# A change to a kernel

A Trainium2 kernel in Tile. Each change is traced through the code before it is run; then its result is given, and at the end why.

## The reference

~~~python
import numpy as np
import jax
import jax.numpy as jnp
def _softmax(x, axis=-1):
    return jax.nn.softmax(x, axis=axis)
def _gelu(x):
    return jax.nn.gelu(x, approximate=True)
def _silu(x):
    return jax.nn.silu(x)
def _sigmoid(x):
    return jax.nn.sigmoid(x)
def _layernorm(x, axis=-1, eps=1e-05):
    m = jnp.mean(x, axis=axis, keepdims=True)
    v = jnp.var(x, axis=axis, keepdims=True)
    return (x - m) / jnp.sqrt(v + eps)
def _scatter_add(tgt, idx, src, axis=0):
    return tgt.at[idx].add(src)
def _segment_sum(src, seg, n):
    return jax.ops.segment_sum(src, seg, n)
kernel_name = 'mk_seq_postln_d1_jaxref_r4_66ff6c'
def setup_inputs(seed: int=0):
    np.random.seed(seed)
    _w = jnp.asarray
    def _L0_attn_setup():
        import jax, jax.numpy as jnp
        import numpy as np
        HID = 512
        H = 16
        QLR = 384
        KVLR = 128
        DN = 128
        DR = 64
        DV = 128
        DQ = DN + DR
        B = 2
        S = 512
        THETA = 10000.0
        EPS = 1e-06
        def rms_norm(x, w, eps=EPS):
            x32 = x.astype(jnp.float32)
            var = jnp.mean(x32 * x32, axis=-1, keepdims=True)
            return (w * (x32 * jax.lax.rsqrt(var + eps))).astype(x.dtype)
        def rotate_half(x):
            x1, x2 = jnp.split(x, 2, axis=-1)
            return jnp.concatenate((-x2, x1), axis=-1)
        def rope_tables(seq_len, dim, base=THETA):
            inv_freq = 1.0 / base ** (jnp.arange(0, dim, 2, dtype=jnp.float32) / dim)
            t = jnp.arange(seq_len, dtype=jnp.float32)
            freqs = jnp.outer(t, inv_freq)
            emb = jnp.concatenate((freqs, freqs), -1)
            return (jnp.cos(emb), jnp.sin(emb))
        key = jax.random.key(seed)
        ks = jax.random.split(key, 8)
        sd = lambda fan_in: 1.0 / np.sqrt(fan_in)
        return {'hidden_states': jax.random.normal(ks[0], (B, S, HID), jnp.float32), 'w_qa': jax.random.normal(ks[1], (QLR, HID), jnp.float32) * sd(HID), 'q_a_ln_w': jnp.ones((QLR,), jnp.float32), 'w_qb': jax.random.normal(ks[2], (H * DQ, QLR), jnp.float32) * sd(QLR), 'w_kva': jax.random.normal(ks[3], (KVLR + DR, HID), jnp.float32) * sd(HID), 'kv_a_ln_w': jnp.ones((KVLR,), jnp.float32), 'w_kvb': jax.random.normal(ks[4], (H * (DN + DV), KVLR), jnp.float32) * sd(KVLR), 'w_o': jax.random.normal(ks[5], (HID, H * DV), jnp.float32) * sd(H * DV)}
    _L0_attn_in = _L0_attn_setup()
    def _L0_ffn_setup():
        import jax, jax.numpy as jnp
        import numpy as np
        key = jax.random.key(seed)
        k1, k2, k3, k4 = jax.random.split(key, 4)
        B, S, D_IN, D_OUT = (4, 1024, 512, 512)
        x = jax.random.normal(k1, (B, S, D_IN), dtype=jnp.float32)
        weight = jax.random.normal(k2, (D_OUT, D_IN), dtype=jnp.float32) * 0.02
        scale_weight = jax.random.uniform(k3, (D_OUT,), dtype=jnp.float32, minval=0.5, maxval=1.5)
        bias = jax.random.normal(k4, (D_OUT,), dtype=jnp.float32) * 0.02
        return {'x': x, 'weight': weight, 'scale_weight': scale_weight, 'bias': bias}
    _L0_ffn_in = _L0_ffn_setup()
    _d = {'L0_attn_hidden_states': _L0_attn_in['hidden_states'], 'L0_attn_w_qa': _L0_attn_in['w_qa'], 'L0_attn_q_a_ln_w': _L0_attn_in['q_a_ln_w'], 'L0_attn_w_qb': _L0_attn_in['w_qb'], 'L0_attn_w_kva': _L0_attn_in['w_kva'], 'L0_attn_kv_a_ln_w': _L0_attn_in['kv_a_ln_w'], 'L0_attn_w_kvb': _L0_attn_in['w_kvb'], 'L0_attn_w_o': _L0_attn_in['w_o'], 'L0_ffn_weight': _L0_ffn_in['weight'], 'L0_ffn_scale_weight': _L0_ffn_in['scale_weight'], 'L0_ffn_bias': _L0_ffn_in['bias']}
    _x0 = _d['L0_attn_hidden_states']
    _d['L0_attn_hidden_states'] = jax.random.normal(jax.random.fold_in(jax.random.key(seed), 1), (1, 2048, 512), dtype=_x0.dtype)
    del _x0
    return _d
def reference(L0_attn_hidden_states, L0_attn_w_qa, L0_attn_q_a_ln_w, L0_attn_w_qb, L0_attn_w_kva, L0_attn_kv_a_ln_w, L0_attn_w_kvb, L0_attn_w_o, L0_ffn_weight, L0_ffn_scale_weight, L0_ffn_bias):
    def _L0_attn_ref(hidden_states, w_qa, q_a_ln_w, w_qb, w_kva, kv_a_ln_w, w_kvb, w_o):
        import jax, jax.numpy as jnp
        import numpy as np
        HID = 512
        H = 16
        QLR = 384
        KVLR = 128
        DN = 128
        DR = 64
        DV = 128
        DQ = DN + DR
        B = 2
        S = 512
        THETA = 10000.0
        EPS = 1e-06
        def rms_norm(x, w, eps=EPS):
            x32 = x.astype(jnp.float32)
            var = jnp.mean(x32 * x32, axis=-1, keepdims=True)
            return (w * (x32 * jax.lax.rsqrt(var + eps))).astype(x.dtype)
        def rotate_half(x):
            x1, x2 = jnp.split(x, 2, axis=-1)
            return jnp.concatenate((-x2, x1), axis=-1)
        def rope_tables(seq_len, dim, base=THETA):
            inv_freq = 1.0 / base ** (jnp.arange(0, dim, 2, dtype=jnp.float32) / dim)
            t = jnp.arange(seq_len, dtype=jnp.float32)
            freqs = jnp.outer(t, inv_freq)
            emb = jnp.concatenate((freqs, freqs), -1)
            return (jnp.cos(emb), jnp.sin(emb))
        b, s, _ = hidden_states.shape
        scale = DQ ** (-0.5)
        cos, sin = rope_tables(s, DR)
        cq = rms_norm(hidden_states @ w_qa.T, q_a_ln_w)
        q = (cq @ w_qb.T).reshape(b, s, H, DQ).transpose(0, 2, 1, 3)
        q_nope, q_pe = (q[..., :DN], q[..., DN:])
        q_pe = q_pe * cos + rotate_half(q_pe) * sin
        ckv = hidden_states @ w_kva.T
        k_pe = ckv[..., KVLR:].reshape(b, s, 1, DR).transpose(0, 2, 1, 3)
        k_pe = k_pe * cos + rotate_half(k_pe) * sin
        ckv_l = rms_norm(ckv[..., :KVLR], kv_a_ln_w)
        kv = (ckv_l @ w_kvb.T).reshape(b, s, H, DN + DV).transpose(0, 2, 1, 3)
        k_nope, v = (kv[..., :DN], kv[..., DN:])
        q_full = jnp.concatenate([q_nope, q_pe], axis=-1)
        k_full = jnp.concatenate([k_nope, jnp.broadcast_to(k_pe, (b, H, s, DR))], axis=-1)
        scores = jnp.einsum('bhqd,bhkd->bhqk', q_full, k_full) * scale
        causal = jnp.triu(jnp.ones((s, s), dtype=bool), k=1)
        scores = jnp.where(causal, -jnp.inf, scores)
        attn = jax.nn.softmax(scores.astype(jnp.float32), axis=-1).astype(q_full.dtype)
        out = jnp.einsum('bhqk,bhkd->bhqd', attn, v)
        out = out.transpose(0, 2, 1, 3).reshape(b, s, H * DV)
        return out @ w_o.T
    def _L0_ffn_ref(x, weight, scale_weight, bias):
        import jax, jax.numpy as jnp
        import numpy as np
        w = weight * scale_weight[:, None]
        out = jnp.einsum('bsi,oi->bso', x, w) + bias
        return out
    x = L0_attn_hidden_states
    x = _layernorm(x + _L0_attn_ref(x, L0_attn_w_qa, L0_attn_q_a_ln_w, L0_attn_w_qb, L0_attn_w_kva, L0_attn_kv_a_ln_w, L0_attn_w_kvb, L0_attn_w_o), axis=-1)
    x = _layernorm(x + _L0_ffn_ref(x, L0_ffn_weight, L0_ffn_scale_weight, L0_ffn_bias), axis=-1)
    return x
_drawn_inputs = setup_inputs
def setup_inputs(seed=0):
    import zlib
    import numpy as np
    out = dict(_drawn_inputs(seed))
    spreads = {'L0_attn_q_a_ln_w': (1.0, 0.6), 'L0_attn_kv_a_ln_w': (1.0, 0.2)}
    factors = {'L0_ffn_bias': 3.389}
    for name, (base, spread) in spreads.items():
        noise = np.random.default_rng([zlib.crc32(name.encode()), seed]).standard_normal(out[name].shape)
        drawn = base * np.exp(spread * noise) if base else spread * noise
        out[name] = jnp.asarray(drawn.astype(out[name].dtype))
    for name, factor in factors.items():
        out[name] = (out[name] * factor).astype(out[name].dtype)
    return out
~~~

## The kernel

This version passes the check below.

~~~python
import math
from contextlib import ExitStack
import concourse.bass as bass
import concourse.tile as tile
from concourse import mybir
from concourse._compat import with_exitstack
from concourse.masks import make_identity
F16 = mybir.dt.float16
BF16 = mybir.dt.bfloat16
F32 = mybir.dt.float32
F32R = mybir.dt.float32r
AF = mybir.ActivationFunctionType
ALU = mybir.AluOpType
AX = mybir.AxisListType
PSUM = bass.MemoryType.PSUM
DRAM = bass.MemoryType.DRAM
P = 128
S = 2048
HID = 512
H = 16
LT = 3
KT = 4
NB = 4
QB = 512
NPAIR = H // 2
SM_SCALE = 192 ** -0.5
V_UP = 1024.0
P_UP = 16384.0
NEG = -1.0e30
def chunks(nk):
    if nk <= 512:
        return [[(0, max(nk, 256))]]
    if nk <= 1024:
        return [[(0, nk // 2), (nk // 2, nk // 2)]]
    if nk == 1152:
        return [[(0, 384), (384, 384)], [(768, 384)]]
    r = nk - 1024
    if r <= 512:
        return [[(0, 512), (512, 512)], [(1024, r)]]
    return [[(0, 512), (512, 512)], [(1024, r // 2), (1024 + r // 2, r // 2)]]
@with_exitstack
def mla_block(ctx: ExitStack, tc: tile.TileContext, a, out):
    nc = tc.nc
    dram = ctx.enter_context(tc.tile_pool(name="dram", bufs=1, space=DRAM))
    const = ctx.enter_context(tc.tile_pool(name="const", bufs=1))
    small = ctx.enter_context(tc.tile_pool(name="small", bufs=6))
    def move(queue, dst, src):
        queue.dma_start(dst.bitcast(F32), src.bitcast(F32))
    def split(ps, h, l, scale=None):
        if scale is None:
            nc.scalar.activation(h, ps, AF.Copy)
            nc.vector.tensor_tensor(l, ps, h.bitcast(F32), ALU.subtract)
        else:
            nc.scalar.activation(h, ps, AF.Copy, scale=scale)
            nc.vector.scalar_tensor_tensor(l, ps, scale, h.bitcast(F32), ALU.mult, ALU.subtract)
    cq_d = [dram.tile([P, 2, LT, QB], F32R, name=f"cq_d{b}") for b in range(NB)]
    wq_d = [dram.tile([P, 2, LT, 512], F32R, name=f"wq_d{g}") for g in range(4)]
    wpe_d = [dram.tile([P, 2, LT, 256], F32R, name=f"wpe_d{g}") for g in range(4)]
    wvo_d = [dram.tile([P, 2, 2, HID], F32R, name=f"wvo_d{p}") for p in range(NPAIR)]
    pe_d = [dram.tile([2, 2, P, QB], F32R, name=f"pe_d{g}") for g in range(2)]
    ot_d = [[dram.tile([P, 4, 256], F32, name=f"ot_d{b}_{p}") for p in range(NPAIR)] for b in range(NB)]
    ident = const.tile([P, P], F32, name="ident")
    make_identity(nc, ident)
    identb = const.tile([P, P], BF16, name="identb")
    nc.vector.tensor_copy(identb, ident)
    maskb = const.tile([P, P], BF16, name="maskb")
    nc.gpsimd.dma_start(maskb, a["mask"])
    ones = const.tile([P, 1], F32, name="ones")
    nhalf = const.tile([P, 4], F32, name="nhalf")
    nc.vector.memset(nhalf, -0.5)
    nc.scalar.activation(ones, nhalf[:, 0:1], AF.Copy, scale=-2.0)
    qln = const.tile([P, LT], F32, name="qln")
    nc.scalar.dma_start(qln, a["qln"])
    kvln = const.tile([P, 1], F32, name="kvln")
    nc.scalar.dma_start(kvln, a["kvln"])
    kvln_o = const.tile([P, 1], F32, name="kvln_o")
    nc.vector.tensor_scalar_mul(kvln_o, kvln, 1.0 / (V_UP * P_UP))
    rq = const.tile([P, S // P], F32, name="rq")
    ctx_kv = ctx.enter_context(ExitStack())
    kv = ctx_kv.enter_context(tc.tile_pool(name="kv", bufs=1))
    Kn = kv.tile([P, 2, S], F32R, name="Kn")
    Kp = kv.tile([P, 2, S], F32R, name="Kp")
    V = [kv.tile([P, 2, 4, P], F16, name=f"V{b}") for b in range(NB)]
    blk = ctx.enter_context(tc.tile_pool(name="blk", bufs=2, side="right"))
    ctx_p = ctx.enter_context(ExitStack())
    prj = ctx_p.enter_context(tc.tile_pool(name="prj", bufs=1, side="right"))
    psum = {}
    ctx_a = ctx.enter_context(ExitStack())
    psum["m"] = ctx_a.enter_context(tc.tile_pool(name="ps_m0", bufs=4, space=PSUM, side="right"))
    psum["s"] = ctx_a.enter_context(tc.tile_pool(name="ps_s0", bufs=2, space=PSUM))
    blk0 = ctx_a.enter_context(tc.tile_pool(name="blk0", bufs=2))
    pa = ctx_a.enter_context(tc.tile_pool(name="pa", bufs=1))
    pa2 = ctx_a.enter_context(tc.tile_pool(name="pa2", bufs=2))
    def split_tile(raw, n, name, step):
        h = pa.tile([P, KT, n], F32R, name=f"{name}_h")
        l = pa.tile([P, KT, n], F32R, name=f"{name}_l")
        for i in range(0, KT, step):
            split(raw[:, i : i + step], h[:, i : i + step], l[:, i : i + step])
        return h, l
    def weights_q(g, direct=None):
        if direct is None:
            wk = pa.tile([P, 4, P], F32, tag="wk", name=f"wk{g}")
            nc.scalar.dma_start(wk, a["wk"][:, 4 * g : 4 * g + 4])
        else:
            wk = direct[2]
        for lt in range(LT):
            sc = qln[:, lt : lt + 1]
            if direct is None:
                raw = pa2.tile([P, 256], F32, tag="wraw", name=f"rpe{g}_{lt}", bufs=3)
                nc.scalar.dma_start(raw, a["wpe"][:, lt, g])
            else:
                raw = direct[4][:, lt]
            if direct is None:
                to = pa2.tile([P, 2, 256], F32R, tag="st", name=f"wpst{g}_{lt}")
            else:
                to = direct[1][:, :, lt]
            split(raw, to[:, 0], to[:, 1], sc)
            move(nc.sync, wpe_d[g][:, :, lt], to)
        for lt in range(LT):
            sc = qln[:, lt : lt + 1]
            if direct is None:
                raw = pa2.tile([P, 4, P], F32, tag="wraw", name=f"wqb{g}_{lt}", bufs=3)
                nc.scalar.dma_start(raw, a["wqb"][g, :, lt])
            else:
                raw = direct[3][:, lt]
            ps = psum["m"].tile([P, 512], F32, tag="m", name=f"ps_wq{g}_{lt}")
            for j in range(4):
                nc.tensor.matmul(ps[:, j * P : (j + 1) * P], raw[:, j, :], wk[:, j, :], start=True, stop=True)
            st = pa2.tile([P, 2, 512], F32R, tag="st", name=f"wst{g}_{lt}")
            if direct is None:
                split(ps, st[:, 0], st[:, 1], sc)
                move(nc.sync, wq_d[g][:, :, lt], st)
            else:
                to = direct[0][:, :, lt]
                split(ps[:, :256], to[:, 0], to[:, 1], sc)
                split(ps[:, 256:], st[:, 0, 256:], st[:, 1, 256:], sc)
                move(nc.sync, wq_d[g][:, :, lt, :256], to)
                move(nc.sync, wq_d[g][:, :, lt, 256:], st[:, :, 256:])
            yield
    def weights_o(h, raw=None, pool=None):
        if raw is None:
            raw = load_o(h, pa, pa2, 3)
        wv, wo = raw
        ps = psum["m"].tile([P, 512], F32, tag="m", name=f"ps_wo{h}")
        nc.tensor.matmul(ps, wv, wo, start=True, stop=True)
        st = (pool or pa2).tile([P, 2, HID], F32R, tag="st", name=f"wost{h}", bufs=1 if pool else None)
        split(ps, st[:, 0], st[:, 1], kvln_o)
        move(nc.gpsimd if pool else nc.sync, wvo_d[h // 2][:, :, h % 2], st)
        yield
    def load_o(h, pool, pool2, bufs):
        wv = pool.tile([P, P], F32, tag="wv", name=f"wv{h}")
        wo = pool2.tile([P, HID], F32, tag="wraw", name=f"wo{h}", bufs=bufs)
        for t, k in ((wv, "wv"), (wo, "wo")):
            (nc.sync if pool is pa else nc.gpsimd).dma_start(t, a[k][:, h])
        return wv, wo
    def weights_later(pool):
        raw = None
        for h in range(H - 16, H + 1):
            nxt = load_o(h, pool, pool, 2) if h < H else None
            if raw:
                yield from weights_o(h - 1, raw, pool)
            raw = nxt
    def rsqrt(dst, ms, n, eps):
        t = small.tile([P, 4], F32, tag="rs", name="rs_t")
        nc.gpsimd.tensor_scalar_add(t[:, :n], ms, eps)
        nc.gpsimd.tensor_tensor(dst, t[:, :n], nhalf[:, :n], ALU.pow)
    def project_x(hb, wkv, wqa, direct=None, raws=None):
        b, o = hb // 2, (hb % 2) * 256
        half = slice(o, o + 256)
        xh = pa2.tile([P, KT, 256], F32R, tag="xh", name=f"xh{hb}")
        xl = pa2.tile([P, KT, 256], F32R, tag="xl", name=f"xl{hb}")
        for kt in range(0, KT, 2):
            if raws is None:
                xr = pa2.tile([P, 2, 256], F32, tag="wraw", name=f"xr{hb}_{kt}", bufs=3)
                nc.scalar.dma_start(xr, a["xT"][hb, :, kt : kt + 2])
            else:
                xr = raws[:, kt : kt + 2]
            split(xr, xh[:, kt : kt + 2], xl[:, kt : kt + 2])
        csk = pa.tile([P, 2, 2, 64], F32, tag="csk", name=f"csk{hb}")
        nc.scalar.dma_start(csk, a["csk"][hb])
        yield
        flip = []
        for i in range(2):
            ps = psum["m"].tile([P, 512], F32, tag="m", name=f"ps_kv{hb}_{i}")
            cols = slice(i * P, (i + 1) * P)
            n = 0
            for kt in range(KT):
                for x_, w_ in ((xh, wkv[0]), (xh, wkv[1]), (xl, wkv[0])):
                    nc.tensor.matmul(ps[:, :256], x_[:, kt, cols], w_[:, kt, :], start=n == 0, stop=n == 11)
                    n += 1
            junk = pa2.tile([P, P], F32, tag="junk", name="junk")
            ms = small.tile([P, 1], F32, tag="ms", name="ms")
            nc.scalar.activation(junk, ps[:, :P], AF.Square, scale=P ** -0.5, accum_out=ms)
            rot = pa2.tile([P, 2, 64], F32, tag="rot", name="rot")
            nc.vector.tensor_tensor(
                rot, ps[:, P:256].rearrange("p (a d) -> p a d", a=2), csk[:, i], ALU.mult
            )
            rk = small.tile([P, 2], F32, tag="rk", name="rk")
            rsqrt(rk[:, 0:1], ms, 1, 1e-6)
            nk = pa2.tile([P, P], F32, tag="nk", name="nk")
            nc.vector.tensor_scalar(nk, ps[:, :P], rk[:, 0:1], None, ALU.mult)
            kp = pa2.tile([P, 2, 64], F32, tag="kp", name="kp")
            for d in range(2):
                nc.gpsimd.tensor_tensor(kp[:, d, :], rot[:, 0, :], rot[:, 1, :], ALU.add)
            t = 2 * (hb % 2) + i
            vh, vl = V[b][:, 0, t, :], V[b][:, 1, t, :]
            nc.scalar.activation(vh, nk, AF.Copy, scale=V_UP)
            nc.vector.scalar_tensor_tensor(vl, nk, V_UP, vh, ALU.mult, ALU.subtract)
            flip.append((nk, kp))
            if i:
                query_norms()
            yield
        acc = pa2.tile([P, 256], F32, tag="acc", name=f"acc{hb}")
        for lt in range(LT):
            ps = psum["m"].tile([P, 512], F32, tag="m", name=f"ps_cq{hb}_{lt}")
            n = 0
            for kt in range(KT):
                for w_, x_ in ((wqa[0], xh), (wqa[0], xl), (wqa[1], xh)):
                    nc.tensor.matmul(
                        ps[:, :256], w_[:, kt, lt * P : (lt + 1) * P], x_[:, kt, :], start=n == 0, stop=n == 11
                    )
                    n += 1
            if direct is None:
                st = pa2.tile([P, 2, 256], F32R, tag="st", name=f"cqst{hb}_{lt}")
                split(ps[:, :256], st[:, 0], st[:, 1])
                move(nc.sync, cq_d[b][:, :, lt, half], st)
            else:
                split(ps[:, :256], direct[:, 0, lt, half], direct[:, 1, lt, half])
            sq = pa2.tile([P, 256], F32, tag="sq", name=f"sq{hb}_{lt}") if lt else acc
            nc.scalar.activation(sq, ps[:, :256], AF.Square, scale=(LT * P) ** -0.5)
            if lt:
                nc.gpsimd.tensor_tensor(acc, acc, sq, ALU.add)
            if lt == 1:
                pt = psum["m"].tile([P, 2, 2, P], F32, tag="m", name=f"ps_kt{hb}")
                for i, (nk, kp) in enumerate(flip):
                    nc.tensor.transpose(pt[:, 0, i, :], nk, ident)
                    nc.tensor.transpose(pt[:, 1, i, :], kp.rearrange("p a d -> p (a d)"), ident)
                cols = slice(hb * 256, (hb + 1) * 256)
                for k_, K in ((0, Kn), (1, Kp)):
                    split(pt[:, k_].rearrange("p a c -> p (a c)"), K[:, 0, cols], K[:, 1, cols])
            yield
        norms.append((hb, acc))
    norms = []
    def query_norms():
        while norms:
            hb, acc = norms.pop()
            ps = psum["m"].tile([P, 512], F32, tag="m", name=f"ps_rq{hb}")
            for t in range(2):
                nc.tensor.matmul(ps[:, t : t + 1], acc[:, t * P : (t + 1) * P], ones, start=True, stop=True)
            msq = small.tile([P, 2], F32, tag="msq", name="msq")
            nc.vector.tensor_copy(msq, ps[:, :2])
            rc = rq[:, 2 * hb : 2 * hb + 2]
            rsqrt(rc, msq, 2, 1e-6)
            nc.gpsimd.tensor_scalar_mul(rc, rc, SM_SCALE)
    state = {}
    def load_block(b):
        cq = prj.tile([P, 2, LT, QB], F32R, tag="cq", name=f"cq{b}")
        if b:
            move(nc.gpsimd, cq, cq_d[b])
        cs = prj.tile([P, 2, QB], F32, tag="cs", name=f"cs{b}")
        (nc.gpsimd if b else nc.sync).dma_start(cs, a["csq"][b])
        state["cq"], state["cs"] = cq, cs
    def project_pe(b, g, direct=None):
        w = prj.tile([P, 2, LT, 256], F32R, tag="wpe", name=f"wpe{b}_{g}") if direct is None else direct
        if direct is None:
            move(nc.gpsimd, w, wpe_d[g])
        cq, cs = state["cq"], state["cs"]
        prod = prj.tile([P, 2, 2, QB], F32, tag="prod", name=f"prod{b}_{g}")
        for x in range(2):
            ps = psum["m"].tile([P, QB], F32, tag="m", name=f"ps_pe{b}_{g}_{x}")
            n = 0
            for lt in range(LT):
                for i, k in ((0, 0), (0, 1), (1, 0)):
                    nc.tensor.matmul(
                        ps, w[:, i, lt, x * P : (x + 1) * P], cq[:, k, lt, :], start=n == 0, stop=n == 8
                    )
                    n += 1
            for k in range(2):
                nc.vector.tensor_tensor(prod[:, k, x, :], ps, cs[:, k ^ x, :], ALU.mult)
            yield
        rp, tp = prod[:, 0], prod[:, 1]
        eng = nc.vector if (b, g) == (0, 0) else nc.gpsimd
        eng.tensor_tensor(rp[:, 0, :], rp[:, 0, :], rp[:, 1, :], ALU.subtract)
        eng.tensor_tensor(rp[:, 1, :], tp[:, 0, :], tp[:, 1, :], ALU.add)
        ph = prj.tile([P, 2, QB], F32R, tag="ph", name=f"ph{b}_{g}")
        pl = tp.bitcast(F32R)
        nc.scalar.activation(ph, rp, AF.Copy)
        if b:
            nc.vector.tensor_tensor(pl, rp, ph.bitcast(F32), ALU.subtract)
        pe = blk.tile([P, 4, QB], F32R, tag="pe", name=f"pe{b}_{g}")
        if b == 0 or (b, g) == (1, 0):
            for j in range(4):
                q = slice(32 * j, 32 * j + 32)
                for x in range(2):
                    nc.scalar.activation(pe[32 * x : 32 * x + 32, j, :], rp[q, x, :], AF.Copy)
                    (nc.gpsimd if (b, g) == (0, 0) and j % 2 else nc.vector).tensor_tensor(
                        pe[64 + 32 * x : 96 + 32 * x, j, :], rp[q, x, :], ph[q, x, :].bitcast(F32), ALU.subtract
                    )
        else:
            for i, src in enumerate((ph, pl)):
                move(nc.gpsimd, pe_d[g % 2][i].rearrange("x p n -> p x n"), src)
            for i in range(2):
                for x in range(2):
                    r0 = 64 * i + 32 * x
                    move(
                        nc.gpsimd,
                        pe[r0 : r0 + 32],
                        pe_d[g % 2][i, x].rearrange("(j r) n -> r j n", j=4),
                    )
        state["pe", b, g] = pe
    def project_nope(b, p, direct=None):
        w = prj.tile([P, 2, LT, 256], F32R, tag="wq", name=f"wq{b}_{p}") if direct is None else direct
        c0 = (p % 2) * 256
        if direct is None:
            move(nc.gpsimd, w, wq_d[p // 2][:, :, :, c0 : c0 + 256])
        cq = state["cq"]
        qn = blk.tile([P, 2, 2, QB], F32R, tag="qn", name=f"qn{b}_{p}")
        for j in range(2):
            ps = psum["m"].tile([P, QB], F32, tag="m", name=f"ps_qn{b}_{p}_{j}")
            n = 0
            for lt in range(LT):
                for i, k in ((0, 0), (0, 1), (1, 0)):
                    nc.tensor.matmul(
                        ps, w[:, i, lt, j * P : (j + 1) * P], cq[:, k, lt, :], start=n == 0, stop=n == 8
                    )
                    n += 1
            split(ps, qn[:, 0, j, :], qn[:, 1, j, :], kvln)
            if j == 1:
                state["qn", b, p] = qn
            yield
    def project(b, p):
        if p == 0:
            load_block(b)
        if p % 2 == 0:
            yield from project_pe(b, p // 2)
        yield from project_nope(b, p)
    def score(ps, c0, w, b, p, j, qt, masked):
        qs = slice(qt * P, (qt + 1) * P)
        qn = state["qn", b, p]
        pe = state["pe", b, p // 2]
        qh, ql = qn[:, 0, j, qs], qn[:, 1, j, qs]
        qp = pe[:, 2 * (p % 2) + j, qs]
        ops = [(qh, Kn, 0), (qh, Kn, 1), (ql, Kn, 0), (qp, Kp, 0), (qp, Kp, 1)]
        n = 0
        for lhs, K, i in ops:
            nc.tensor.matmul(ps[:, :w], lhs, K[:, i, c0 : c0 + w], start=n == 0, stop=n == 4)
            if n == 1 and masked is not None and not (b and (b < 3 or j)):
                nc.tensor.matmul(ps[:, masked : masked + P], identb, maskb, start=False, stop=False)
            n += 1
        if masked is not None and (b and (b < 3 or j)):
            dg = ps[:, masked : masked + P]
            nc.vector.tensor_tensor(dg, dg, maskb, ALU.add)
    def head_scores(pool, b, p, j, qt, nk, prev):
        t = 4 * b + qt
        r = rq[:, t : t + 1]
        cks = chunks(nk)
        nt = len(cks)
        neg = small.tile([P, 2], F32, tag="neg", name="neg")
        tiles = []
        for ti, ck in enumerate(cks):
            if b == 2 and ti == 1:
                ps = psum["t"].tile([P, 1, 512], F32, tag="t", name=f"s{b}_{p}_{qt}_{j}_{ti}", bufs=2)
            else:
                ps = psum["s"].tile(
                    [P, 2, 512], F32, tag="s", name=f"s{b}_{p}_{qt}_{j}_{ti}", bufs=2 if b == 2 else 3
                )
            w = ck[0][1]
            for ci, (c0, w) in enumerate(ck):
                d = nk - P - c0
                score(ps[:, ci, :], c0, w, b, p, j, qt, d if 0 <= d < w else None)
            v = ps[:, : len(ck), :w]
            if ti == nt - 1 == 0:
                next(prev, None)
            nc.vector.tensor_reduce(neg[:, ti : ti + 1], v, axis=AX.XY, op=ALU.max, negate=True)
            tiles.append((v, ck[0][0], len(ck), w))
            if ti < nt - 1:
                next(prev, None)
                next(prev, None)
        bias = small.tile([P, 1], F32, tag="bias", name="bias")
        if nt == 1:
            nc.vector.tensor_scalar(bias, neg[:, 0:1], r, None, ALU.mult)
        else:
            nc.vector.tensor_scalar(bias, neg[:, 0:1], neg[:, 1:2], r, ALU.min, ALU.mult)
        for _ in prev:
            pass
        pr = pool.tile([P, nk], F32, tag="pr", name=f"pr{b}_{p}_{qt}_{j}")
        sums = small.tile([P, 2], F32, tag="sums", name="sums")
        for ti, (v, c0, n, w) in enumerate(tiles):
            nc.scalar.activation(
                pr[:, c0 : c0 + n * w].rearrange("p (a c) -> p a c", a=n),
                v,
                AF.Exp,
                bias=bias,
                scale=r,
                accum_out=sums[:, ti : ti + 1],
            )
        inv = small.tile([P, 1], F32, tag="inv", name="inv")
        if nt == 1:
            nc.vector.tensor_scalar(inv, sums[:, 0:1], 1.0 / P_UP, None, ALU.mult)
        else:
            nc.vector.tensor_scalar(inv, sums[:, 0:1], sums[:, 1:2], 1.0 / P_UP, ALU.add, ALU.mult)
        nc.vector.reciprocal(inv, inv)
        return pr, inv
    def head_probs(pool, b, p, j, qt, nk, PT, pr, inv):
        hl = pool.tile([P, 2, nk], F16, tag="hl", name=f"hl{b}_{p}_{qt}_{j}")
        step = nk if nk <= 1024 else nk // 2
        cuts = [slice(c, c + step) for c in range(0, nk, step)]
        for c in cuts:
            nc.scalar.activation(hl[:, 0, c], pr[:, c], AF.Copy, scale=inv)
        yield
        for c in cuts:
            nc.vector.scalar_tensor_tensor(hl[:, 1, c], pr[:, c], inv, hl[:, 0, c], ALU.mult, ALU.subtract)
            if c != cuts[-1]:
                yield
        n2 = 2 * nk
        nc.sync.dma_start_transpose(
            PT[:, j * n2 : (j + 1) * n2].rearrange("p (k q) -> p k q", q=P), hl.rearrange("p a c -> p (a c)")
        )
    def pair_scores(pool, b, p, qt, nk):
        t = 4 * b + qt
        r = rq[:, t : t + 1]
        w = max(nk, 256)
        ps = psum["s"].tile([P, 2, 512], F32, tag="s", name=f"s{b}_{p}_{qt}")
        for j in range(2):
            score(ps[:, j, :], 0, w, b, p, j, qt, nk - P)
        neg = small.tile([P, 2], F32, tag="neg", name="neg")
        nc.vector.tensor_reduce(neg, ps[:, :, :nk], axis=AX.X, op=ALU.max, negate=True)
        bias = small.tile([P, 2], F32, tag="bias", name="bias")
        nc.vector.tensor_scalar(bias, neg, r, None, ALU.mult)
        pr = pool.tile([P, 2, nk], F32, tag="pr", name=f"pr{b}_{p}_{qt}")
        sums = small.tile([P, 2], F32, tag="sums", name="sums")
        for j in range(2):
            nc.scalar.activation(
                pr[:, j, :], ps[:, j, :nk], AF.Exp, bias=bias[:, j : j + 1], scale=r, accum_out=sums[:, j : j + 1]
            )
        inv = small.tile([P, 2], F32, tag="inv", name="inv")
        nc.vector.tensor_scalar(inv, sums, 1.0 / P_UP, None, ALU.mult)
        nc.vector.reciprocal(inv, inv)
        return pr, inv
    def pair_probs(pool, b, p, qt, nk, PT, pr, inv):
        hl = pool.tile([P, 2, 2, nk], F16, tag="hl", name=f"hl{b}_{p}_{qt}")
        for j in range(2):
            iv = inv[:, j : j + 1]
            nc.scalar.activation(hl[:, j, 0, :], pr[:, j, :], AF.Copy, scale=iv)
            nc.vector.scalar_tensor_tensor(hl[:, j, 1, :], pr[:, j, :], iv, hl[:, j, 0, :], ALU.mult, ALU.subtract)
        nc.sync.dma_start_transpose(
            PT[:, : 4 * nk].rearrange("p (k q) -> p k q", q=P), hl.rearrange("p j a c -> p (j a c)")
        )
        yield
    def values(b, p, qt, nk, PT):
        kts = nk // P
        v = PT[:, : 4 * nk].rearrange("p (j a k q) -> p j a k q", j=2, a=2, k=kts)
        ps = psum["m"].tile([P, 512], F32, tag="m", name=f"o{b}_{p}_{qt}")
        n = 0
        for k in range(kts):
            if k == kts // 2:
                yield
            vt = V[k // 4]
            for i, l in ((0, 0), (0, 1), (1, 0)):
                nc.tensor.matmul(
                    ps[:, :256], vt[:, i, k % 4, :], v[:, :, l, k, :], start=n == 0, stop=n == 3 * kts - 1
                )
                n += 1
        ot = blk.tile([P, 256], F32, tag="ot", name=f"ot{b}_{p}_{qt}")
        nc.scalar.activation(ot, ps[:, :256], AF.Copy)
        nc.gpsimd.dma_start(ot_d[b][p][:, qt, :], ot)
        yield
    fillers = []
    def fill(n=1):
        while n > 0 and fillers:
            try:
                next(fillers[0])
                n -= 1
            except StopIteration:
                fillers.pop(0)
    def drain():
        while fillers:
            fill()
    wkv_r = blk.tile([P, KT, 256], F32, tag="pe", name="wkv_r")
    wqa_r = blk.tile([P, KT, LT * P], F32, tag="pe", name="wqa_r")
    x_r = [blk.tile([P, KT, 256], F32, tag="qn", name=f"x_r{hb}") for hb in range(2)]
    wqb_r = prj.tile([P, LT, 4, P], F32, tag="prod", name="wqb_r")
    wpe_r = prj.tile([P, LT, 256], F32, tag="ph", name="wpe_r")
    wk0 = pa.tile([P, 4, P], F32, tag="wk", name="wk0")
    for kt in range(0, KT, 2):
        nc.sync.dma_start(x_r[0][:, kt : kt + 2], a["xT"][0, :, kt : kt + 2])
        nc.sync.dma_start(wkv_r[:, kt : kt + 2], a["wkv"][:, kt : kt + 2])
    for kt in range(0, KT, 2):
        nc.sync.dma_start(wqa_r[:, kt : kt + 2], a["wqa"][:, kt : kt + 2])
    nc.sync.dma_start(x_r[1], a["xT"][1])
    nc.sync.dma_start(wk0, a["wk"][:, 0:4])
    nc.sync.dma_start(wqb_r, a["wqb"][0])
    nc.sync.dma_start(wpe_r, a["wpe"][:, :, 0])
    load_block(0)
    wpe0 = prj.tile([P, 2, LT, 256], F32R, tag="wpe", name="wpe0_0")
    wq0 = prj.tile([P, 2, LT, 256], F32R, tag="wq", name="wq0_0")
    wkv = split_tile(wkv_r, 256, "wkv", 2)
    wqa = split_tile(wqa_r, LT * P, "wqa", 1)
    for hb in range(2):
        for _ in project_x(hb, wkv, wqa, state["cq"], x_r[hb]):
            pass
    for _ in weights_q(0, (wq0, wpe0, wk0, wqb_r, wpe_r)):
        pass
    query_norms()
    for _ in project_nope(0, 0, wq0):
        pass
    for _ in project_pe(0, 0, wpe0):
        pass
    for _ in weights_q(1):
        pass
    def rest_of_x():
        for i in range(2, 8):
            yield from project_x(i, wkv, wqa)
        query_norms()
    def rest_of_w():
        for g in range(2, 4):
            yield from weights_q(g)
        for h in range(H - 16):
            yield from weights_o(h)
    held = []
    side = [rest_of_x(), rest_of_w()]
    probs, vals = [], []
    def flush():
        while probs:
            for _ in probs.pop():
                pass
    def units(pool, ring, b):
        lag = min(ring.shape[1] // (2048 * (b + 1)) - 1, 3)
        for p in range(NPAIR):
            if p + 1 < NPAIR:
                fillers.append(project(b, p + 1))
            elif b + 1 < NB:
                fillers.append(project(b + 1, 0))
            if b == NB - 1 and p == NPAIR - 1:
                ctx_p.close()
                state["pcr"] = ctx.enter_context(tc.tile_pool(name="pcr", bufs=2, side="right", reuse_waits="tile"))
            for qt in range(4):
                nk = (4 * b + qt + 1) * P
                if (b, p, qt) == (0, NPAIR - 1, 3):
                    s0, PT = -4 * nk, prj.tile([P, 4 * nk], F16, tag="prod", name="carry")
                else:
                    s0 = room(2048 * (b + 1), ring.shape[1])
                    PT = ring[:, s0 : s0 + 4 * nk]
                vg = values(b, p, qt, nk, PT)
                if nk <= 512:
                    pi = pair_scores(pool, b, p, qt, nk)
                    flush()
                    probs.append(pair_probs(pool, b, p, qt, nk, PT, *pi))
                    fill()
                    next(side[0], None)
                    next(side[1], None)
                    if qt > 1:
                        next(side[0], None)
                    run_values(lag)
                    run_values(lag)
                else:
                    for j in range(2):
                        prev = probs.pop() if probs else iter(())
                        pi = head_scores(pool, b, p, j, qt, nk, prev)
                        probs.append(head_probs(pool, b, p, j, qt, nk, PT, *pi))
                        if b == 2 and j == 0 and qt % 2:
                            next(side[0], None)
                        if j != (b == 1 and p < 7) or qt == 0 and (b == 1 and p < 7 or b == 2 and p > 0):
                            fill()
                        run_values(lag)
                vals.append([vg, 0, s0, s0 + 4 * nk])
            drain()
    def half_values():
        next(vals[0][0])
        vals[0][1] += 1
        if vals[0][1] == 2:
            vals.pop(0)
    def run_values(depth):
        for _ in range(1 + len(vals) - depth):
            half_values()
    def room(n, size):
        while True:
            for c in range(0, size - n + 1, n):
                if all(c + n <= v[2] or c >= v[3] for v in vals):
                    return c
            if len(vals) == 1:
                flush()
            half_values()
    def finish():
        flush()
        while vals:
            half_values()
    ring0 = pa.tile([P, 3 * 2048], F16, name="ring0")
    units(blk0, ring0, 0)
    for g in side + [weights_o(H - 16 + i, w) for i, w in enumerate(held)]:
        for _ in g:
            pass
    flush()
    while len(vals) > 1:
        half_values()
    ctx_a.close()
    ctx_m = ctx.enter_context(ExitStack())
    psum["m"] = ctx_m.enter_context(tc.tile_pool(name="ps_m", bufs=2, space=PSUM, side="right", reuse_waits="tile"))
    blk13 = ctx_m.enter_context(tc.tile_pool(name="blk13", bufs=2, reuse_waits="tile"))
    ring = blk13.tile([P, 12 * 2048], F16, name="ring", bufs=1)
    side[:] = [weights_later(blk13)]
    with tc.manual_schedule(engines={mybir.EngineType.PE}):
        for b in range(1, NB):
            with ExitStack() as ctx_s:
                for k in ("t", "s") if b == 2 else "s":
                    psum[k] = ctx_s.enter_context(
                        tc.tile_pool(name=f"ps_{k}{b}", bufs=1, space=PSUM, reuse_waits="tile")
                    )
                units(blk13, ring, b)
    pcr = state["pcr"]
    wvo = [pcr.tile([P, 2, 2, HID], F32R, name=f"wvo{p}", bufs=1) for p in range(2)]
    for p in range(2):
        move(nc.gpsimd, wvo[p], wvo_d[p])
    ps_a = ctx.enter_context(tc.tile_pool(name="ps_a", bufs=4, space=PSUM, reuse_waits="tile"))
    finish()
    ctx_m.close()
    ctx_kv.close()
    ps_f = ctx.enter_context(tc.tile_pool(name="ps_f", bufs=2, space=PSUM, reuse_waits="tile"))
    pc = ctx.enter_context(tc.tile_pool(name="pc", bufs=1, reuse_waits="tile"))
    wvo += [pc.tile([P, 2, 2, HID], F32R, name=f"wvo{p}") for p in range(2, 6)]
    for p in range(2, 6):
        move(nc.gpsimd, wvo[p], wvo_d[p])
    fsc = pc.tile([P, HID], F32, name="fsc")
    nc.gpsimd.dma_start(fsc, a["fsc"].partition_broadcast(P))
    fb = pc.tile([P, HID], F32, name="fb")
    nc.gpsimd.dma_start(fb, a["fb"].partition_broadcast(P))
    fw = pc.tile([P, 2, KT, HID], F32R, name="fw")
    ohl = [[pc.tile([P, 4, 256], F32R, name=f"ohl{p}_{i}") for i in range(2)] for p in range(4)]
    wvo += [pc.tile([P, 2, 2, HID], F32R, name=f"wvo{p}") for p in range(6, NPAIR)]
    for p in range(6, NPAIR):
        move(nc.gpsimd, wvo[p], wvo_d[p])
    def load_fw(kt):
        raw = pc.tile([P, HID], F32, tag="xb", name=f"fraw{kt}", bufs=2)
        nc.scalar.dma_start(raw, a["fw"][:, kt])
        nc.vector.tensor_tensor(raw, raw, fsc, ALU.mult)
        split(raw, fw[:, 0, kt, :], fw[:, 1, kt, :])
    def layer_norm(dst, src):
        st = small.tile([P, 6], F32, tag="bn", name="bn")
        nc.vector.bn_stats(st, src)
        mv = small.tile([P, 2], F32, tag="mv", name="mv")
        nc.vector.bn_aggr(mv, st)
        r = small.tile([P, 1], F32, tag="lnr", name="lnr")
        rsqrt(r, mv[:, 1:2], 1, 1e-5)
        nc.vector.tensor_scalar(dst, src, mv[:, 0:1], r, ALU.subtract, ALU.mult)
    def latent(b, p, last):
        o = pcr.tile([P, 4, 256], F32, tag="o", name=f"o{b}_{p}")
        nc.sync.dma_start(o, ot_d[b][p])
        if last and p >= 4:
            oh, ol = ohl[p - 4]
        else:
            oh = pcr.tile([P, 4, 256], F32R, tag="oh", name=f"oh{b}_{p}")
            ol = pcr.tile([P, 4, 256], F32R, tag="ol", name=f"ol{b}_{p}")
        split(o, oh, ol)
        return oh, ol
    def accumulate(acc, p, t, oh, ol):
        for j in range(2):
            c = slice(j * P, (j + 1) * P)
            for n, (l, i) in enumerate(((oh, 0), (oh, 1), (ol, 0))):
                nc.tensor.matmul(
                    acc,
                    l[:, t, c],
                    wvo[p][:, i, j, :],
                    start=p == 0 and j == 0 and n == 0,
                    stop=p == NPAIR - 1 and j == 1 and n == 2,
                )
    def residual(b, t, acc):
        x = pc.tile([P, HID], F32, tag="x", name=f"x{b}_{t}", bufs=4)
        nc.sync.dma_start(x, a["x"][4 * b + t])
        nc.vector.tensor_tensor(x, acc, x, ALU.add)
        return x
    def first_norm(b, t, x):
        x1 = pc.tile([P, HID], F32, tag="x1", name=f"x1_{b}_{t}", bufs=4)
        layer_norm(x1, x)
        return x1
    def ffn(t, x1):
        pt = ps_f.tile([P, KT, P], F32, tag="tp", name=f"tp{t}")
        for kt in range(KT):
            nc.tensor.transpose(pt[:, kt, :], x1[:, kt * P : (kt + 1) * P], ident)
        xt = pc.tile([P, 2, KT, P], F32R, tag="xt", name=f"xt{t}", bufs=2)
        split(pt, xt[:, 0], xt[:, 1])
        xb = pc.tile([P, HID], F32, tag="xb", name=f"xb{t}", bufs=2)
        nc.gpsimd.tensor_tensor(xb, x1, fb, ALU.add)
        yield 1
        ps = ps_f.tile([P, HID], F32, tag="ff", name=f"ff{t}")
        n = 0
        for kt in range(KT):
            for l, i in ((0, 0), (0, 1), (1, 0)):
                nc.tensor.matmul(ps, xt[:, l, kt, :], fw[:, i, kt, :], start=n == 0, stop=n == 11)
                n += 1
        nc.vector.tensor_tensor(xb, ps, xb, ALU.add)
        layer_norm(xb, xb)
        nc.sync.dma_start(out[0, t * P : (t + 1) * P, :], xb)
    late = []
    def advance(n=1):
        for _ in range(n):
            if late and next(late[0], None) is None:
                late.pop(0)
    ET = mybir.EngineType
    CUT = 2
    with tc.manual_schedule(engines={ET.PE}):
        order = [(b, p) for b in range(NB) for p in range(NPAIR)]
        cuts = {order[0]: latent(0, 0, False)}
        for b in range(NB):
            last = b == NB - 1
            accs = [ps_a.tile([P, HID], F32, tag="acc", name=f"acc{b}_{t}") for t in range(4)]
            for p in range(CUT if last else NPAIR):
                nxt = order[NPAIR * b + p + 1]
                cuts[nxt] = latent(*nxt, nxt[0] == NB - 1)
                for t in range(4):
                    accumulate(accs[t], p, t, *cuts[b, p])
                    if (p, t) in ((1, 2), (2, 0), (2, 2), (3, 0), (3, 2), (4, 0), (4, 2), (5, 0)):
                        advance()
                if b == 0 and p >= 4:
                    load_fw(p - 4)
            if last:
                for p in range(CUT + 1, NPAIR):
                    cuts[b, p] = latent(b, p, True)
            if not last:
                xs = [residual(b, t, accs[t]) for t in range(4)]
                late += [ffn(4 * b + t, first_norm(b, t, xs[t])) for t in range(4)]
                continue
            for t in range(4):
                for i, p in enumerate(range(CUT, NPAIR)):
                    accumulate(accs[t], p, t, *cuts[b, p])
                    advance(((2, 0, 0, 1, 1, 0), (1, 1, 0, 1, 1, 0), (1, 0, 1, 0, 1, 0), (0, 0, 0, 0, 1, 0))[t][i])
                late.append(ffn(4 * b + t, first_norm(b, t, residual(b, t, accs[t]))))
        while late:
            advance()
def _layout(i):
    import numpy as np
    x = np.asarray(i["L0_attn_hidden_states"])[0]
    wqa = np.asarray(i["L0_attn_w_qa"])
    wqb = np.asarray(i["L0_attn_w_qb"]).reshape(H, 192, LT * P)
    wkva = np.asarray(i["L0_attn_w_kva"])
    wkvb = np.asarray(i["L0_attn_w_kvb"]).reshape(H, 256, P)
    wo = np.asarray(i["L0_attn_w_o"])
    d = {}
    d["x"] = x.reshape(S // P, P, HID)
    d["xT"] = x.T.reshape(KT, P, 2 * NB, 256).transpose(2, 1, 0, 3)
    pe = wkva[P:]
    w = np.concatenate([wkva[:P], pe, pe[32:], pe[:32]], 0)
    d["wkv"] = w.T.reshape(KT, P, 256).transpose(1, 0, 2)
    d["wqa"] = wqa.T.reshape(KT, P, LT * P).transpose(1, 0, 2)
    d["qln"] = np.asarray(i["L0_attn_q_a_ln_w"]).reshape(LT, P).T
    d["kvln"] = np.asarray(i["L0_attn_kv_a_ln_w"]).reshape(P, 1)
    d["wqb"] = wqb[:, :P].reshape(4, 4, P, LT, P).transpose(0, 2, 3, 1, 4)
    wpe = wqb[:, P:].reshape(4, 4, 2, 32, LT, P)
    d["wpe"] = wpe.transpose(5, 4, 0, 2, 1, 3).reshape(P, LT, 4, 256)
    d["wk"] = wkvb[:, :P].transpose(1, 0, 2)
    d["wv"] = wkvb[:, P:].transpose(1, 0, 2)
    d["wo"] = wo.T.reshape(H, P, HID).transpose(1, 0, 2)
    d["fw"] = np.asarray(i["L0_ffn_weight"]).T.reshape(KT, P, HID).transpose(1, 0, 2)
    d["fsc"] = np.asarray(i["L0_ffn_scale_weight"])
    d["fb"] = np.asarray(i["L0_ffn_bias"])
    f32 = np.float32
    power = (10000.0 ** (np.arange(0, 64, 2) / 64)).astype(f32)
    freqs = np.outer(np.arange(S, dtype=f32), f32(1) / power).astype(f32)
    cos = np.cos(freqs.astype(np.float64)).astype(f32)
    sin = np.sin(freqs.astype(np.float64)).astype(f32)
    csq = np.stack([np.tile(cos.T, (4, 1)), np.tile(sin.T, (4, 1))], 1)
    d["csq"] = csq.reshape(P, 2, NB, QB).transpose(2, 0, 1, 3)
    csk = np.stack([np.concatenate([cos, cos], 1), np.concatenate([-sin, sin], 1)], 1)
    d["csk"] = csk.reshape(2 * NB, 2, P, 2, 64).transpose(0, 2, 1, 3, 4)
    d["mask"] = np.triu(np.full((P, P), NEG, f32), 1)
    return {k: np.ascontiguousarray(v) for k, v in d.items()}
def kernel(**inputs):
    import concourse.bacc as bacc
    from concourse.bass_utils import run_bass_kernel_spmd
    arrays = _layout(inputs)
    nc = bacc.Bacc("TRN2", target_bir_lowering=False, num_devices=1)
    args = {
        k: nc.dram_tensor(f"in_{k}_dram", v.shape, mybir.dt.from_np(v.dtype), kind="ExternalInput").ap()
        for k, v in arrays.items()
    }
    out = nc.dram_tensor("out_0_dram", (1, S, HID), F32, kind="ExternalOutput").ap()
    with tile.TileContext(nc, schedule_with_timeline_sim=True) as tc:
        mla_block(tc, args, out)
    r = run_bass_kernel_spmd(nc, [{f"in_{k}_dram": v for k, v in arrays.items()}], core_ids=[0])
    return r.results[0]["out_0_dram"]
~~~

## The check

Each version is built for the chip and then run in the instruction-level simulator with its race detector on. The run must end, and the outputs must be finite and agree with the reference within bounds. A version can fail by a data race, a semaphore race, a deadlock, NaN or inf, wrong values, a read of memory that it has not written, or a refusal by the build. The simulator fills memory that was never written with NaN and refuses most reads of bytes that still belong to an earlier tile. Tile gives a tile its slot at its first write; tiles of one tag take their slots in the order in which the code first writes them, while other ready work may be reordered; a deadlock over slots is found when the kernel is built. The race detector takes semaphore waits and drains, with what follows from them, as order. Queue order serves between TensorE's matmuls and transposes, except in the row-tile case below; on another engine it does not order a compute instruction's write after an earlier compute instruction's read, whatever the distance. It also counts as data races, when nothing orders them, two engines on one PSUM bank and 32-partition quadrant, reads included; two matmuls from different row tiles of one tiling mode into one bank and quadrant; and two Pool instructions in which different Q7 cores both read or both write the same 16 partitions, the cores being counted from each operand's start partition. A wait on an engine's compute instruction covers its earlier compute instructions. Most reads of SBUF or PSUM bytes last written under another tensor's name are refused, padding included.

## Change 1, to the kernel above

~~~diff
--- before.py
+++ after.py
@@ -548,7 +548,8 @@
                     probs.append(pair_probs(pool, b, p, qt, nk, PT, *pi))
                     fill()
                     next(side[0], None)
-                    next(side[1], None)
+                    if p and qt == 2:
+                        next(side[1], None)
                     if qt > 1:
                         next(side[0], None)
                     run_values(lag)
~~~

### Trace

1. The diff has one hunk, in `units`, in the branch `nk <= 512`. `next(side[1], None)` becomes conditional on `p and qt == 2`. It alters how fast the generator `rest_of_w()` is traced. It touches `wq_d[2..3]`, `wpe_d[2..3]`, tags `wk`, `wraw`, `st`, PSUM tag `m`, and the readers `project_pe` and `project_nope` (tags `wpe`, `wq`).

2. When does the line run? `nk = (4 * b + qt + 1) * P` is at most 512 only for b = 0, qt = 0..3. There `side[1]` is `rest_of_w()`. For b ≥ 1 the branch is never entered, so the shorter list `[weights_later(blk13)]` is not indexed at 1.

3. Steps of `rest_of_w()`. `range(H - 16)` is empty, so only `weights_q(2)` and `weights_q(3)` run. Each has one `yield` per lt in its second loop. The first loop has none.
- Call 1: `wpe_d[2]` lt 0..2, and `wq_d[2][:, :, 0]`.
- Call 2: `wq_d[2][:, :, 1]`.
- Call 3: `wq_d[2][:, :, 2]`.
- Call 4: `wpe_d[3]` lt 0..2, and `wq_d[3][:, :, 0]`.
- Call 5: `wq_d[3][:, :, 1]`.
- Call 6: `wq_d[3][:, :, 2]`.

4. Timing of the calls. Before the change all six fell in p = 0 and p = 1. After it there is one call per pair, at qt = 2: call k falls in p = k, for k = 1..6. At p = 7 the call exhausts the generator.

5. Readers. During pair p the filler is `project(0, p + 1)`. Each qt runs one `fill()`, placed before the `next(side...)` lines, and `drain()` ends the pair. An even pair index gives four steps: `project_pe` x = 0 (fill at qt 0), x = 1 (qt 1), the tail of `project_pe` plus `project_nope` j = 0 (qt 2), j = 1 (qt 3). An odd index gives two steps: `project_nope` j = 0 at qt 0, j = 1 at qt 1. Each load stands at the top of its generator.

6. First trips. `project(0, 1)`, `(0, 2)` and `(0, 3)` read `wq_d[0]`, `wpe_d[1]` and `wq_d[1]`. These come from `weights_q(0, ...)` and `weights_q(1)`, both run to the end before `units`. The change does not reach them.

7. Pair p = 3, filler `project(0, 4)`. At qt = 0, `move(nc.gpsimd, w, wpe_d[g])` with g = 2 reads `wpe_d[2]`, written whole by call 1 at p = 1. That closes. At qt = 2, `fill()` enters `project_nope(0, 4)` and traces `move(nc.gpsimd, w, wq_d[p // 2][:, :, :, c0 : c0 + 256])` with `wq_d[2]`, c0 = 0, all three lt. Is lt = 2 written by then? Only calls 1 and 2 have been traced. Call 3 is in this same trip, but the order is `fill()`, `next(side[0], None)`, then `next(side[1], None)`. The read is traced before `move(nc.sync, wq_d[g][:, :, lt], st)` for lt = 2. No other line writes `wq_d[2]`.

8. What orders the two DMAs? Tile draws dependencies from trace order. The read gets waits on the writes of lt 0 and lt 1. The later write of lt 2 is placed after the read as a write-after-read. The pair is therefore ordered, so no race arises, but the order is the wrong way round. On every schedule the load reads `wq_d[2][:, :, 2, 0:256]`, 128 × 2 × 256 × 4 = 262,144 bytes that nothing has written.

9. Consequence. Tile `wq0_4` receives unwritten content in `w[:, i, 2, :]`. The matmuls with lt = 2 carry it into `qn0_4`, then scores, `ot_d[0][4]` and output rows 0..511. If the load is not stopped as a read of unwritten memory, the NaN fill travels this path. The printed lines do not show which of the two reports is raised, and the Trainium skill does not say.

10. Remaining readers. `project(0, 5)` loads `wq_d[2]` at p = 4, qt = 0, after call 3, and is sound. `project(0, 6)` loads `wpe_d[3]` at p = 5, qt = 0, after call 4 at p = 4. Its `project_nope` loads `wq_d[3]` at the fill of p = 5, qt = 2, before calls 5 and 6, so lt 1 and lt 2 are unwritten. `project(0, 7)` loads `wq_d[3]` at p = 6, qt = 0, before call 6, and misses lt 2. These faults come later.

11. Slots and space. No tile, tag or shape is added. Each call writes and consumes its `wraw`, `st` and `m` tiles before its `yield`. `wk{g}` alone spans calls, and its last reader, call 3, precedes the write of `wk3` in call 4. No slot cycle appears, so the build should succeed.

12. Weighing. The build is expected to pass and Tile orders every access. The first fault is certain on every schedule: the load of `wq_d[2]` at p = 3, qt = 2 reads an lt = 2 slice never written. NaN in `qn0_4` would follow that read. The forecast is a failure at the read of unwritten memory, with NaN as the alternative report.

Verdict before the run: it reads memory that it has not written, or goes out of bounds (chance of passing: 3 in 100).

### Result

The version produced NaN or inf.

~~~text
NonfiniteError: wq_d2_69 has 65536 nan elements, 33.33333333333333%
~~~

## Trying a fix

Step 7 found this fault: in `wq_d2_69`, 65536 elements are 128 × 2 × 256, the lt = 2 third of the slice. Step 10 gives the same slip for `wq_d[3]`. Calls 3 and 6 must precede the qt = 2 fills of pairs 3 and 5.

~~~diff
--- before.py
+++ after.py
@@ -549,5 +549,5 @@
                     fill()
                     next(side[0], None)
-                    if p and qt == 2:
+                    if qt == 1:
                         next(side[1], None)
                     if qt > 1:
~~~

Call k now falls in pair k - 1 at qt = 1. Call 3 comes in pair 2, call 4 in pair 3, and call 6 in pair 5 one trip before the fill that loads `wq_d[3]`, so every load follows its writes. One call per pair remains. The new interleaving with `rest_of_x()` on `wraw`, `st` and `m` could form a slot cycle, but each call finishes those tiles before yielding, so a pass is likely. Chance of passing: 93 in 100.

The patched version passed the check.

The pass confirms that no load read an unwritten slice in the simulator, and that the feared slot cycle did not form. The patch cures the fault: one call per pair at qt = 1 puts all writes of `wq_d[2]` and of `wq_d[3]` before the first load of each. It gives up the skipping of p = 0. Moving `next(side[1], None)` above `fill()` would mend `wq_d[2]`, but not `wq_d[3]`, whose sixth call would still come at p = 6. The patched version was not run on a chip.

## Why change 1 failed

The rule comes from how Tile orders accesses: the write of a slice must be traced before the read that needs it, because a write traced later is ordered after the read and cannot supply it. Before the change, the unconditional `next(side[1], None)` finished all six steps by p = 1, qt = 1, ahead of every load of `wq_d[2]` and `wq_d[3]`.

A chip would be harmed too (not run): the load would take stale DRAM bytes as the lt = 2 third of the `wq` weights for heads 8 and 9 of rows 0..511, and the loads of step 10 would do the like for heads 12 to 15.

The trace in hindsight. The forecast was right on the failure and its cause, and wrong on the report: step 12 and the verdict put a read of unwritten memory first, and the run reported NaN, the alternative. Step 7 decided it and holds. The result settles step 9's doubt: the unwritten slice is reported as NaN under `wq_d2` itself, not downstream in `qn0_4` as steps 9 and 12 sketched. It also bears out step 11, since the build succeeded. Step 8 rested on how Tile orders a read traced before a write, which is not printed; the result agrees with it. Step 10's faults on `wq_d[3]` hold by the code, but the run stopped earlier. The patched version removes them together with the first, so no run showed them alone.

To carry over. When a change moves the steps of a generator that fills tiles, or of one that reads them, number the steps, place each on the loop trip where it is traced, and check that every slice is written before each load that needs it, including the order of lines inside one trip.
